# Layernorm emitted in small steps, norm checks lagged over a three-deep square buffer, and q/k stores moved to the GpSimd queue

A Trainium2 kernel in raw Bass, reviewed for correctness before it was run.

## The reference

~~~python
import numpy as np
import jax
import jax.numpy as jnp
def _softmax(x, axis=-1):
    return jax.nn.softmax(x, axis=axis)
def _gelu(x):
    return jax.nn.gelu(x, approximate=True)
def _silu(x):
    return jax.nn.silu(x)
def _sigmoid(x):
    return jax.nn.sigmoid(x)
def _layernorm(x, axis=-1, eps=1e-05):
    m = jnp.mean(x, axis=axis, keepdims=True)
    v = jnp.var(x, axis=axis, keepdims=True)
    return (x - m) / jnp.sqrt(v + eps)
def _scatter_add(tgt, idx, src, axis=0):
    return tgt.at[idx].add(src)
def _segment_sum(src, seg, n):
    return jax.ops.segment_sum(src, seg, n)
kernel_name = 'mk_seq_preln_d1_jaxref_r2_746ca2'
def setup_inputs(seed: int=0):
    np.random.seed(seed)
    _w = jnp.asarray
    def _L0_attn_setup():
        import jax, jax.numpy as jnp
        import numpy as np
        B, S, E, H = (2, 1024, 512, 16)
        HD = E // H
        LAMBDA_INIT = 0.8
        EPS = 1e-06
        key = jax.random.key(seed)
        ks = jax.random.split(key, 8)
        return {'x': jax.random.normal(ks[0], (B, S, E), dtype=jnp.float32), 'w_qkv': jax.random.normal(ks[1], (E, 3 * E), dtype=jnp.float32) * E ** (-0.5), 'wo': jax.random.normal(ks[2], (E, E), dtype=jnp.float32) * E ** (-0.5), 'lambda_q1': jax.random.normal(ks[3], (HD,), dtype=jnp.float32) * 0.1, 'lambda_q2': jax.random.normal(ks[4], (HD,), dtype=jnp.float32) * 0.1, 'lambda_k1': jax.random.normal(ks[5], (HD,), dtype=jnp.float32) * 0.1, 'lambda_k2': jax.random.normal(ks[6], (HD,), dtype=jnp.float32) * 0.1, 'norm_w': jnp.ones((H, HD), dtype=jnp.float32)}
    _L0_attn_in = _L0_attn_setup()
    def _L0_ffn_setup():
        import jax, jax.numpy as jnp
        import numpy as np
        def _bitlinear(x, w_latent):
            scale = jax.lax.stop_gradient(jnp.clip(jnp.mean(jnp.abs(w_latent), axis=1, keepdims=True), 1e-05, None))
            tern = jnp.clip(jnp.round(w_latent / scale), -1.0, 1.0)
            w = w_latent + jax.lax.stop_gradient(tern - w_latent)
            return x @ (w * scale).T
        key = jax.random.key(seed)
        ks = jax.random.split(key, 6)
        dim, hidden, rank = (512, 2048, 16)
        B, S = (4, 2048)
        x = jax.random.normal(ks[0], (B, S, dim), dtype=jnp.float32)
        w_fc = 0.02 * jax.random.normal(ks[1], (hidden, dim), dtype=jnp.float32)
        w_proj = 0.02 * jax.random.normal(ks[2], (dim, hidden), dtype=jnp.float32)
        u = 0.02 * jax.random.normal(ks[3], (hidden, rank), dtype=jnp.float32)
        v = 0.02 * jax.random.normal(ks[4], (rank, dim), dtype=jnp.float32)
        fast_b = jax.random.normal(ks[5], (rank, rank), dtype=jnp.float32)
        gate = jnp.float32(0.05)
        return {'x': x, 'fast_b': fast_b, 'w_fc': w_fc, 'w_proj': w_proj, 'u': u, 'v': v, 'gate': gate}
    _L0_ffn_in = _L0_ffn_setup()
    _d = {'L0_attn_x': _L0_attn_in['x'], 'L0_attn_w_qkv': _L0_attn_in['w_qkv'], 'L0_attn_wo': _L0_attn_in['wo'], 'L0_attn_lambda_q1': _L0_attn_in['lambda_q1'], 'L0_attn_lambda_q2': _L0_attn_in['lambda_q2'], 'L0_attn_lambda_k1': _L0_attn_in['lambda_k1'], 'L0_attn_lambda_k2': _L0_attn_in['lambda_k2'], 'L0_attn_norm_w': _L0_attn_in['norm_w'], 'L0_ffn_fast_b': _L0_ffn_in['fast_b'], 'L0_ffn_w_fc': _L0_ffn_in['w_fc'], 'L0_ffn_w_proj': _L0_ffn_in['w_proj'], 'L0_ffn_u': _L0_ffn_in['u'], 'L0_ffn_v': _L0_ffn_in['v'], 'L0_ffn_gate': _L0_ffn_in['gate']}
    _x0 = _d['L0_attn_x']
    _d['L0_attn_x'] = jax.random.normal(jax.random.fold_in(jax.random.key(seed), 1), (8, 1024, 512), dtype=_x0.dtype)
    del _x0
    return _d
def reference(L0_attn_x, L0_attn_w_qkv, L0_attn_wo, L0_attn_lambda_q1, L0_attn_lambda_q2, L0_attn_lambda_k1, L0_attn_lambda_k2, L0_attn_norm_w, L0_ffn_fast_b, L0_ffn_w_fc, L0_ffn_w_proj, L0_ffn_u, L0_ffn_v, L0_ffn_gate):
    def _L0_attn_ref(x, w_qkv, wo, lambda_q1, lambda_q2, lambda_k1, lambda_k2, norm_w):
        import jax, jax.numpy as jnp
        import numpy as np
        B, S, E, H = (2, 1024, 512, 16)
        HD = E // H
        LAMBDA_INIT = 0.8
        EPS = 1e-06
        b, s, e = x.shape
        qkv = x @ w_qkv
        q, k, v = jnp.split(qkv, 3, axis=-1)
        def to_heads(t):
            return t.reshape(b, s, H, HD).transpose(0, 2, 1, 3)
        q, k, v = (to_heads(q), to_heads(k), to_heads(v))
        q1, q2 = jnp.split(q, 2, axis=-1)
        k1, k2 = jnp.split(k, 2, axis=-1)
        scale = 1.0 / jnp.sqrt(jnp.asarray(HD, dtype=x.dtype))
        a1 = jax.nn.softmax(jnp.einsum('bhsd,bhtd->bhst', q1, k1) * scale, axis=-1)
        a2 = jax.nn.softmax(jnp.einsum('bhsd,bhtd->bhst', q2, k2) * scale, axis=-1)
        lam = jnp.exp(jnp.dot(lambda_q1, lambda_k1)) - jnp.exp(jnp.dot(lambda_q2, lambda_k2)) + LAMBDA_INIT
        a = a1 - lam * a2
        out = jnp.einsum('bhst,bhtd->bhsd', a, v)
        rms = jnp.sqrt(jnp.mean(out * out, axis=-1, keepdims=True) + EPS)
        out_n = out / rms * norm_w[None, :, None, :] * (1.0 - LAMBDA_INIT)
        out_cat = out_n.reshape(b, H * s, HD)
        out_final = out_cat.transpose(0, 2, 1).reshape(b, s, e)
        return out_final @ wo
    def _L0_ffn_ref(x, fast_b, w_fc, w_proj, u, v, gate):
        import jax, jax.numpy as jnp
        import numpy as np
        def _bitlinear(x, w_latent):
            scale = jax.lax.stop_gradient(jnp.clip(jnp.mean(jnp.abs(w_latent), axis=1, keepdims=True), 1e-05, None))
            tern = jnp.clip(jnp.round(w_latent / scale), -1.0, 1.0)
            w = w_latent + jax.lax.stop_gradient(tern - w_latent)
            return x @ (w * scale).T
        h = _bitlinear(x, w_fc) + gate * (x @ v.T @ fast_b.T @ u.T)
        r = jnp.maximum(h, 0.0)
        return _bitlinear(r * r, w_proj)
    x = L0_attn_x
    x = x + _L0_attn_ref(_layernorm(x, axis=-1), L0_attn_w_qkv, L0_attn_wo, L0_attn_lambda_q1, L0_attn_lambda_q2, L0_attn_lambda_k1, L0_attn_lambda_k2, L0_attn_norm_w)
    x = x + _L0_ffn_ref(_layernorm(x, axis=-1), L0_ffn_fast_b, L0_ffn_w_fc, L0_ffn_w_proj, L0_ffn_u, L0_ffn_v, L0_ffn_gate)
    return x
_drawn_inputs = setup_inputs
def setup_inputs(seed=0):
    import zlib
    import numpy as np
    out = dict(_drawn_inputs(seed))
    spreads = {'L0_attn_norm_w': (1.0, 0.2)}
    factors = {'L0_attn_lambda_q1': 2.892,
     'L0_attn_lambda_k1': 5.667,
     'L0_attn_lambda_k2': 3.179,
     'L0_ffn_fast_b': 8.0,
     'L0_ffn_u': 8.0,
     'L0_ffn_v': 8.0}
    for name, (base, spread) in spreads.items():
        noise = np.random.default_rng([zlib.crc32(name.encode()), seed]).standard_normal(out[name].shape)
        drawn = base * np.exp(spread * noise) if base else spread * noise
        out[name] = jnp.asarray(drawn.astype(out[name].dtype))
    for name, factor in factors.items():
        out[name] = (out[name] * factor).astype(out[name].dtype)
    return out
~~~

## The kernel before

This version passed the check below.

Parts that the change does not touch are left out, as marked.

~~~python
import numpy as np
import concourse.bass as bass
from concourse import mybir
from contextlib import ExitStack
F32 = mybir.dt.float32
FR = mybir.dt.float32r
BF16 = mybir.dt.bfloat16
I32 = mybir.dt.int32
ALU = mybir.AluOpType
ACT = mybir.ActivationFunctionType
AX = mybir.AxisListType
B, S, E, H, HD = 8, 1024, 512, 16, 32
HID, RANK = 2048, 16
NP = H // 2
SCALE = float(1.0 / np.sqrt(np.float32(HD)))
LAMBDA_INIT = 0.8
RING = 2
NPB = 4
LAG = 2
SAFE = 32.0
class Queues:
    ENGINES = ("tensor", "scalar", "vector", "gpsimd", "sync")
# ... lines 23 to 27 left out
    def sem(self, name):
        s = self.ctx.enter_context(self.nc.semaphore(name))
        self.value[name] = 0
        return (name, s)
    def op(self, engine, fn, waits=(), tok=False):
        sem = self.done[engine] if tok else None
        self.items[engine].append((fn, [w for w in waits if w is not None], sem, 1))
        if tok:
            self.value[sem[0]] += 1
            return (sem, self.value[sem[0]])
        return None
    def dma(self, engine, sem, dst, src, waits=(), **how):
        self.items[engine].append((lambda e: e.dma_start(dst, src, **how), [w for w in waits if w is not None], sem, 16))
        self.value[sem[0]] += 16
        return (sem, self.value[sem[0]])
# ... lines 43 to 49 left out
    def play(self, block):
        at = {"tensor": block.tensor, "scalar": block.scalar, "vector": block.vector, "gpsimd": block.gpsimd,
              "sync": block.sync}
        def body(name):
            def run(eng):
                seen = {}
                for fn, waits, sem, inc in self.items[name]:
                    for (wname, wsem), v in waits:
                        if seen.get(wname, 0) < v:
                            eng.wait_ge(wsem, v)
# ... lines 60 to 63 left out
                    if sem is not None:
                        ins.then_inc(sem[1], inc)
            at[name](run)
        for name in self.ENGINES:
            body(name)
def build(nc, x, wqkv, wo, lq1, lq2, lk1, lk2, norm_w, fast_b, w_fc, w_proj, u, v, gate, out):
    x2d = nc.dram_tensor("x2_scratch", [B * S, E], F32, kind="Internal").ap()
    qsc = nc.dram_tensor("q_scratch", [2, 4, 8, 3, 16, S], BF16, kind="Internal").ap()
    ksc = nc.dram_tensor("k_scratch", [2, 4, 8, 3, 16, S], BF16, kind="Internal").ap()
    with ExitStack() as top:
        Q = Queues(nc, top)
        op, dma = Q.op, Q.dma
        ps = top.enter_context(nc.psum_tensor("ps", [128, 8, 512], F32))
        def sbuf(ctx, name, shape, dt=F32):
            return ctx.enter_context(nc.sbuf_tensor(name, shape, dt))
        ident = sbuf(top, "ident", [128, 128])
        small = sbuf(top, "small", [128, 64])
        ind = sbuf(top, "ind", [128, 8])
        eps5, eps6, neglam, gatec = small[:, 0:1], small[:, 1:2], small[:, 2:3], small[:, 3:4]
        op("scalar", lambda e: (e.preload_act_table_set("natural_log_exp_and_others"), None)[1])
        t_c0 = [op("gpsimd", lambda e: e.memset(ident[:], 0.0), tok=True),
                op("gpsimd", lambda e: e.memset(ind[:], 1.0), tok=True)]
        t_ident = op("gpsimd", lambda e: e.affine_select(out=ident[:], in_=ident[:], compare_op=ALU.not_equal, fill=1.0,
                     base=0, pattern=[[-1, 128]], channel_multiplier=1), [t_c0[0]], tok=True)
        t_i1 = op("gpsimd", lambda e: e.affine_select(out=ind[:], in_=ind[:], compare_op=ALU.is_ge, fill=0.0,
                  base=0, pattern=[[-16, 8]], channel_multiplier=1), [t_c0[1]], tok=True)
        t_ind = op("gpsimd", lambda e: e.affine_select(out=ind[:], in_=ind[:], compare_op=ALU.is_ge, fill=0.0,
                   base=15, pattern=[[16, 8]], channel_multiplier=-1), [t_i1], tok=True)
        t_eps = [op("gpsimd", lambda e: e.memset(eps5, 1e-5), tok=True),
                 op("gpsimd", lambda e: e.memset(eps6, 1e-6), tok=True)]
        s_small = Q.sem("s_small")
        t_gate = dma("sync", s_small, gatec, gate.partition_broadcast(128))
        ln_prev = []
        def layernorm(xin, xout, mv, st6, rs, ln_t, n, waits, wout=()):
            t = []
            for i in range(n):
                t.append(op("vector", lambda e, i=i: e.bn_stats(st6[:, i, :], xin[:, i, :]), [*waits, *ln_prev], tok=True))
            for i in range(n):
                a = op("vector", lambda e, i=i: e.bn_aggr(mv[:, i, :], st6[:, i, :]), [t[i]], tok=True)
            var = mv[:, 0:n, 1]
            l1 = op("scalar", lambda e: e.activation(ln_t[:, 0:n], var, ACT.Ln, bias=eps5), [a] + t_eps, tok=True)
            l2 = op("scalar", lambda e: e.activation(rs[:, 0:n], ln_t[:, 0:n], ACT.Exp, scale=-0.5), [l1], tok=True)
            h = ln_t[:, 8:8 + n]
            g = ln_t[:, 16:16 + n]
            c1 = op("vector", lambda e: e.tensor_tensor(h, rs[:, 0:n], rs[:, 0:n], ALU.mult), [l2], tok=True)
            c2 = op("vector", lambda e: e.tensor_scalar(g, var, 1e-5, -0.5, ALU.add, ALU.mult), [a], tok=True)
            c3 = op("vector", lambda e: e.tensor_tensor(h, h, g, ALU.mult), [c1, c2], tok=True)
            c4 = op("vector", lambda e: e.scalar_tensor_tensor(out=rs[:, 8:8 + n], in0=h, scalar=1.5, in1=rs[:, 0:n],
                    op0=ALU.add, op1=ALU.mult), [c3], tok=True)
            for i in range(n):
                last = op("vector", lambda e, i=i: e.tensor_scalar(xout[:, i, :], xin[:, i, :], mv[:, i, 0:1],
                          rs[:, 8 + i:9 + i], ALU.subtract, ALU.mult), [c4, *wout], tok=True)
            ln_prev[:] = [last]
            return last
        with ExitStack() as g1:
            wqh = sbuf(g1, "wqh", [128, 4, 3 * E], FR)
            wql = sbuf(g1, "wql", [128, 4, 3 * E], FR)
            woh = sbuf(g1, "woh", [128, 4, E], FR)
            wol = sbuf(g1, "wol", [128, 4, E], FR)
            qst = sbuf(g1, "qst", [128, RING, 4, S], BF16)
            kst = sbuf(g1, "kst", [128, RING, 4, S], BF16)
            vt = sbuf(g1, "vt", [128, 8, E])
            acc = sbuf(g1, "acc", [128, 2, 2 * S])
            xin = sbuf(g1, "xin", [128, 4, E])
            xth = sbuf(g1, "xth", [128, 4, 512], FR)
            xtl = sbuf(g1, "xtl", [128, 4, 512], FR)
            rl = sbuf(g1, "rl", [128, 2, E])
            ot = sbuf(g1, "ot", [128, E])
            sq = sbuf(g1, "sq", [128, E])
            oth = sbuf(g1, "oth", [128, 4, 128], FR)
            otl = sbuf(g1, "otl", [128, 4, 128], FR)
            xr = sbuf(g1, "xr", [128, E])
            sqb = sbuf(g1, "sqb", [128, 2, E], BF16)
            indb = sbuf(g1, "indb", [128, 8], BF16)
            blk = sbuf(g1, "blk", [128, 128])
            ones = sbuf(g1, "ones", [128, 32])
            nw = sbuf(g1, "nw", [128, NP])
            mx = sbuf(g1, "mx", [128, 128])
            mh = sbuf(g1, "mh", [32, 3, 128], BF16)
            mr = sbuf(g1, "mr", [32, 128])
            mv = sbuf(g1, "mv", [128, 4, 2])
            st6 = sbuf(g1, "st6", [128, 4, 6])
            rs = sbuf(g1, "rs", [128, 16])
            ln_t = sbuf(g1, "ln_t", [128, 24])
            nmx = sbuf(g1, "nmx", [8, 40])
            fl = sbuf(g1, "fl", [1, 1], I32)
            lam = sbuf(g1, "lam", [128, 4, HD])
            with ExitStack() as al:
                pr = sbuf(al, "pr", [128, NPB, 2, S])
            with ExitStack() as al:
                hml = sbuf(al, "hml", [128, 4, 3, 512], BF16)
                r1 = sbuf(al, "r1", [128, 2, 512])
            with ExitStack() as al:
# ... lines 157 to 159 left out
            s_x = Q.sem("s_x")
            s_hml = [Q.sem(f"s_hml{i}") for i in range(4)]
            s_ring = [Q.sem(f"s_ring{i}") for i in range(RING)]
            s_mh = Q.sem("s_mh")
# ... lines 164 to 167 left out
            def x_chunk(b, c):
                return x[b, c * 512:(c + 1) * 512, :].rearrange("(t p) e -> p t e", p=128)
            t_x = dma("sync", s_x, xin[:], x_chunk(0, 0))
            wqk = wqkv.rearrange("(k p) n -> p k n", p=128)
# ... lines 172 to 182 left out
            t_woh = op("scalar", lambda e: e.activation(woh[:], wst[:, :, 0:E], ACT.Copy), [t_w2], tok=True)
            t_wol = op("vector", lambda e: e.tensor_tensor(wol[:], wst[:, :, 0:E], woh[:], ALU.subtract), [t_woh], tok=True)
            dt_ = small[:, 8:16]
            tl = [op("vector", lambda e, i=i: e.tensor_tensor(lam[:, 2 * i, :], lam[:, 2 * i, :], lam[:, 2 * i + 1, :],
                     ALU.mult), [t_nw], tok=True) for i in range(2)]
            tl = [op("vector", lambda e, i=i: e.tensor_reduce(dt_[:, i:i + 1], lam[:, 2 * i, :], AX.X, ALU.add),
                     [tl[i]], tok=True) for i in range(2)]
            t_le = op("scalar", lambda e: e.activation(dt_[:, 2:4], dt_[:, 0:2], ACT.Exp), tl, tok=True)
            t_ld = op("vector", lambda e: e.tensor_tensor(dt_[:, 4:5], dt_[:, 3:4], dt_[:, 2:3], ALU.subtract), [t_le], tok=True)
            t_lam = op("vector", lambda e: e.tensor_scalar(neglam, dt_[:, 4:5], -LAMBDA_INIT, None, ALU.add), [t_ld], tok=True)
            t_nw = op("vector", lambda e: e.tensor_scalar(nw[:], nw[:], 1.0 - LAMBDA_INIT, None, ALU.mult), [t_nw], tok=True)
            t_indb = op("vector", lambda e: e.tensor_copy(indb[:], ind[:]), [t_ind], tok=True)
            tc = [op("vector", lambda e: e.memset(blk[:], 0.0), tok=True),
                  op("vector", lambda e: e.memset(ones[:], 1.0), tok=True),
# ... lines 197 to 201 left out
            bank = {i: [] for i in range(8)}
            p_free = [[t_wol, t_woh] for _ in range(NPB)]
            d1_free = [t_wol, t_woh]
            acc_free = [[], []]
            ring_free = [[] for _ in range(RING)]
            hml_free = [[] for _ in range(4)]
            vt_free = []
            mh_free = []
            r_free = [[], []]
            xr_free = []
            sq_free = []
            ot_free = []
            ot_w = []
            r1_free = [[], []]
            ott_free = []
            sqb_free = [[], []]
            xin_free = []
            xt_free = []
            xt_tok = {}
            events = {}
            slot = [0]
            dense = [True]
            def at(delay, fn):
                events.setdefault(slot[0] + delay, []).append(fn)
            def tick():
                if dense[0]:
                    filler()
                for fn in events.pop(slot[0], []):
                    fn()
                slot[0] += 1
            fill = []
# ... lines 233 to 235 left out
            def with_bank(bk, fn):
                if not busy[bk]:
                    busy[bk] = True
                    return fn(bk)
                at(1, lambda: with_bank(bk, fn))
            def read(bk, toks):
                bank[bk] = toks
                busy[bk] = False
            def filler():
                if urgent:
                    urgent.pop(0)()
                elif fill:
                    fill.pop(0)()
            reg = {}
            def turn(k, bk, t_ln, early):
# ... lines 251 to 254 left out
                def out():
                    a = op("scalar", lambda e: e.activation(xth[:, k, :], ps[:, bk, :], ACT.Copy), [t, *xt_free], tok=True)
                    d = op("vector", lambda e: e.tensor_tensor(xtl[:, k, :], ps[:, bk, :], xth[:, k, :], ALU.subtract),
                           [a, *xt_free], tok=True)
                    xt_tok[k] = d
                    xin_free[:] = [t]
                    read(bk, [a, d])
                    if early and k < 3:
                        with_bank(6, lambda b6: fill.append(lambda: turn(k + 1, b6, t_ln, True)))
                if early:
                    at(1, out)
                else:
                    out()
            def project(dst, mcol, lhs, waits):
                n = 0
                for k in range(4):
                    for w, xx in ((wqh, xth), (wql, xth), (wqh, xtl)):
                        if lhs == "w":
                            f = lambda e, k=k, w=w, xx=xx, n=n: e.matmul(
                                dst, w[:, k, mcol:mcol + 128], xx[:, k, :], start=(n == 0), stop=(n == 11))
                        else:
                            f = lambda e, k=k, w=w, xx=xx, n=n: e.matmul(
                                dst, xx[:, k, lhs * 128:(lhs + 1) * 128], w[:, k, mcol:mcol + 512],
                                start=(n == 0), stop=(n == 11))
                        t = op("tensor", f, [*waits, xt_tok[k]], tok=(n == 11))
                        n += 1
                return t
            mcount = [0]
            vcount = [0]
            def qk_tile(b, c, m):
                i = mcount[0]
                mcount[0] += 1
                bk = i % 4
                t = project(ps[:, bk, :], m * 128, "w", [t_wl, *bank[bk]])
                hb, rb_ = i % 4, i % 2
                p = ps[:, bk, :]
                h_, m_, l_ = (hml[:, hb, j, :] for j in range(3))
                a = op("scalar", lambda e: e.activation(h_, p, ACT.Copy), [t, *hml_free[hb], *d1_free], tok=True)
                d1 = op("vector", lambda e: e.tensor_tensor(r1[:, rb_, :], p, h_, ALU.subtract), [a, *d1_free, *r1_free[rb_]], tok=True)
                d2 = op("vector", lambda e: e.tensor_copy(m_, r1[:, rb_, :]), [d1], tok=True)
                d3 = op("vector", lambda e: e.tensor_tensor(l_, r1[:, rb_, :], m_, ALU.subtract), [d2], tok=True)
                bank[bk] = [a, d1]
                r1_free[rb_] = [d3]
                g = op("gpsimd", lambda e: e.tensor_tensor(sqb[:, rb_, :], h_, h_, ALU.mult), [a, *sqb_free[rb_]], tok=True)
                sc = (qsc if m < 4 else ksc)[b % 2, m % 4]
                order = (0, 1, 2) if m < 4 else (2, 1, 0)
                for cc, part in enumerate(order):
                    td = dma("sync", s_hml[hb], sc[:, cc, :, c * 512:(c + 1) * 512], hml[:, hb, part, :], [a, d3])
                hml_free[hb] = [td, g]
                nb = 4
                def norms():
                    tn = op("tensor", lambda e: e.matmul(ps[0:8, nb, :], indb[:], sqb[:, rb_, :], start=True, stop=True),
                            [g, t_indb, *bank[nb]], tok=True)
                    dn = op("vector", lambda e: e.tensor_reduce(nmx[0:8, c * 8 + m:c * 8 + m + 1], ps[0:8, nb, :], AX.X,
                            ALU.max), [tn], tok=True)
                    bank[nb] = [dn]
                    sqb_free[rb_] = [tn]
                    return dn
                return norms, td
            def v_tile(c, st):
                i = mcount[0]
                mcount[0] += 1
                bk = i % 4
                t = project(ps[:, bk, :], 2 * E, st, [t_wl, *bank[bk]])
                a = op("scalar", lambda e: e.activation(vt[:, c * 4 + st, :], ps[:, bk, :], ACT.Copy),
                       [t, *vt_free], tok=True)
                bank[bk] = [a]
                return t, a
            def flag(t_n):
                a = op("vector", lambda e: e.tensor_tensor(nmx[:, 16:24], nmx[:, 0:8], nmx[:, 8:16], ALU.max), [t_n], tok=True)
                a = op("vector", lambda e: e.tensor_tensor(nmx[:, 24:28], nmx[:, 16:20], nmx[:, 20:24], ALU.mult), [a], tok=True)
                a = op("vector", lambda e: e.tensor_scalar(nmx[:, 28:32], nmx[:, 24:28], (SAFE / SCALE) ** 2, None,
                       ALU.is_gt), [a], tok=True)
                a = op("vector", lambda e: e.tensor_reduce(nmx[:, 32:33], nmx[:, 28:32], AX.X, ALU.max), [a], tok=True)
                t = op("tensor", lambda e: e.matmul(ps[0:1, 4, 0:1], nmx[0:8, 32:33], ones[0:8, 0:1], start=True, stop=True),
                       [a, t_ones, *bank[4]], tok=True)
                d = op("vector", lambda e: e.tensor_copy(fl[:], ps[0:1, 4, 0:1]), [t], tok=True)
# ... lines 332 to 334 left out
                def load(name):
                    def fn(e):
                        reg[name] = e.value_load(fl[0:1, 0:1], min_val=0, max_val=8)
                    return fn
                op("tensor", load("tensor"), [d])
                op("vector", load("vector"), [d])
                return z
            def load_pair(b, q, t_sc):
                r = (b * NP + q) % RING
# ... lines 344 to 351 left out
                return t
            def shift_pair(b, q, t_zero, t_stack, t_act):
                r = (b * NP + q) % RING
                base_pe, base_dve = Q.value["s_gpe"], Q.value["s_gdve"]
# ... lines 356 to 376 left out
                def dve(e):
                    with e.If(reg["vector"] > 0):
# ... lines 379 to 384 left out
                        e.wait_ge(spe, base_pe + 33)
                        e.tensor_scalar(mh[:, 0, :], ps[0:32, 0, 0:128], -1.0, None, ALU.mult).then_inc(sdve, 1)
                        e.wait_ge(sdve, base_dve + 33)
                        e.scalar_tensor_tensor(out=mr[:], in0=ps[0:32, 0, 0:128], scalar=-1.0, in1=mh[:, 0, :],
                                               op0=ALU.mult, op1=ALU.subtract).then_inc(sdve, 1)
                        e.wait_ge(sdve, base_dve + 34)
                        e.tensor_copy(mh[:, 1, :], mr[:]).then_inc(sdve, 1)
                        e.wait_ge(sdve, base_dve + 35)
                        e.tensor_tensor(mh[:, 2, :], mr[:], mh[:, 1, :], ALU.subtract).then_inc(sdve, 1)
                    with e.Else():
                        e.sem_inc(sdve, n_dve)
# ... lines 396 to 404 left out
            def post_half(b, p, j, t_pv, t_acc):
# ... lines 406 to 479 left out
                def p_hl():
# ... lines 481 to 486 left out
                    assert pairs_out[0] == b * NP + p
                    st["xr"] = dma("sync", s_xr, xr[:], x[b].rearrange("(d g) e -> g d e", g=32)[4 * p:4 * p + 4], xr_free)
                    at(2, lambda: with_bank(6, p_wo))
                def p_wo(a0):
                    st["bw"] = a0
                    todo = [(k, o_, w_) for k in range(4) for o_, w_ in ((oth, woh), (oth, wol), (otl, woh))]
                    def piece(m):
                        for n in (m, m + 1):
                            k, o_, w_ = todo[n]
                            t = op("tensor", lambda e, k=k, o_=o_, w_=w_, n=n: e.matmul(
                                ps[:, a0, :], o_[:, k, :], w_[:, k, :], start=(n == 0), stop=(n == 11)),
                                [st["hl"], t_wol] + (bank[a0] if n == 0 else []), tok=(n == 11))
                        if m == 10:
                            ott_free[:] = [t]
                            st["wo"] = t
                            at(1, p_x2)
                    for m in range(0, 12, 2):
                        fill.append(lambda m=m: piece(m))
                def p_x2():
                    rows = x2d[b * S:(b + 1) * S, :].rearrange("(d g) e -> g d e", g=32)[4 * p:4 * p + 4]
                    a0 = st["bw"]
                    d = op("vector", lambda e: e.tensor_tensor(xr[:], ps[:, a0, :], xr[:], ALU.add),
                           [st["wo"], st["xr"]], tok=True)
                    read(a0, [d])
                    t = dma("sync", s_x2, rows, xr[:], [d])
                    xr_free[:] = [t]
                    pairs_out[0] += 1
                at(2, lambda: with_bank(7, p_l))
            ln_tok = {}
            def prefetch_x(b, c):
                ln_tok["x"] = dma("sync", s_x, xin[:], x_chunk(b, c), xin_free)
            def prefetch_ln(b, c):
                ln_tok["ln"] = layernorm(xin, xin, mv, st6, rs, ln_t, 4, [ln_tok["x"]])
            ln_tok["x"] = t_x
            prefetch_ln(0, 0)
            for b in range(B):
                t_sc = {}
                pend = []
                t_n = None
                for c in range(2):
                    if c == 1 or b == 0:
                        for k in range(4):
                            turn(k, k, ln_tok["ln"], False)
                    if c == 0:
                        prefetch_x(b, 1)
                    for m in (0, 4, 1, 5, 2, 6, 3, 7):
                        nrm, td = qk_tile(b, c, m)
                        t_sc.setdefault(m % 4, []).append(td)
                        if c == 1 and m == 6:
                            tl_ = {q: load_pair(b, q, t_sc[0]) for q in range(RING)}
                        if pend:
                            t_n = pend.pop()()
                        pend.append(nrm)
                        if c == 0 and m == 5:
                            prefetch_ln(b, 1)
                        tick()
                    t_n = pend.pop()()
                    if c == 1:
                        t_zero = flag(t_n)
                    for st in range(4):
                        t_vp, t_va = v_tile(c, st)
                        tick()
                    xt_free[:] = [t_vp]
                d1_end = [t_vp] + [w for f in hml_free for w in f]
                for s in range(NPB):
                    p_free[s] = list(d1_end)
                dense[0] = False
                exp_tok = {}
                s_tok = [None, None]
                last_pv = [None]
                t_ring = {0: shift_pair(b, 0, t_zero, tl_[0], [])}
                if b + 1 < B:
                    prefetch_x(b + 1, 0)
                add_tok = [None]
                sum_tok = {}
                def pv(g, half):
                    q, j, t = g // 16, (g // 8) % 2, g % 8
                    sl = g % NPB
                    for c4 in range(4):
                        hh, ch = c4 // 2, c4 % 2
                        col, s0 = (2 * q + hh) * HD, 256 * half
                        tk = op("tensor", lambda e, c4=c4, hh=hh, ch=ch, col=col, t=t, j=j, sl=sl, s0=s0: e.matmul(
                            ps[32 * c4:32 * c4 + 32, 4 + j, s0:s0 + 256], vt[:, t, col:col + HD],
                            pr[:, sl, hh, ch * 512 + s0:ch * 512 + s0 + 256], start=(t == 0 and half == 0), stop=(t == 7),
                            skip_group_check=True),
                            [exp_tok[g], t_va] + (bank[4 + j] if t == 0 and half == 0 else []), tok=(c4 == 3))
                    if half == 0:
                        return
                    last_pv[0] = tk
                    p_free[sl].append(tk)
                    if t == 7:
                        post_half(b, q, j, tk, sum_tok[(q, j)])
                for g in range(16 * NP):
# ... lines 580 to 589 left out
                    def expo(hh, tk, sl=sl):
# ... lines 591 to 593 left out
                        bank[2 * hh + 1] = [a]
                        return a
                    t0 = score(0)
                    if g >= LAG:
# ... lines 598 to 605 left out
                    if t == 1:
                        d = op("vector", lambda e, j=j, s0=(g - 1) % NPB, s1=sl: e.tensor_tensor(
                            acc[:, j, :], pr[:, s0, :, :].rearrange("p a n -> p (a n)"),
                            pr[:, s1, :, :].rearrange("p a n -> p (a n)"), ALU.add), [exp_tok[g], *acc_free[j]], tok=True)
                        p_free[(g - 1) % NPB].append(d)
                        p_free[sl].append(d)
                        add_tok[0] = d
                    elif t > 1:
                        d = op("vector", lambda e, j=j, s1=sl: e.tensor_tensor(
                            acc[:, j, :], acc[:, j, :], pr[:, s1, :, :].rearrange("p a n -> p (a n)"), ALU.add),
                            [exp_tok[g], add_tok[0]], tok=True)
                        p_free[sl].append(d)
                        add_tok[0] = d
                    if t == 7:
                        sum_tok[(q, j)] = add_tok[0]
                    if g % 16 == 15:
                        ring_free[r] = [tS]
                        if q + RING < NP:
                            tl_[q + RING] = load_pair(b, q + RING, t_sc[(q + RING) // 2])
                    if g % 16 == 8 and q + 1 < NP:
                        t_ring[q + 1] = shift_pair(b, q + 1, t_zero, tl_[q + 1], [exp_tok[g]])
                    if b + 1 < B and g == 84:
                        prefetch_ln(b + 1, 0)
                    if b + 1 < B and g == 92:
                        with_bank(6, lambda b6: fill.append(lambda: turn(0, b6, ln_tok["ln"], True)))
                    tick()
                for i in range(LAG):
                    pv(16 * NP - LAG + i, 0)
                    pv(16 * NP - LAG + i, 1)
                dense[0] = True
                vt_free[:] = [last_pv[0]]
                d1_free = [last_pv[0], add_tok[0]]
            while events or fill or urgent:
                tick()
            Q.fence([(s_x2, Q.value["s_x2"])])
        with ExitStack() as g2:
            tT = sbuf(g2, "tT", [128, 4, HID], FR)
            tP = sbuf(g2, "tP", [128, 16, E], FR)
            w2s = sbuf(g2, "w2s", [128, HID], FR)
# ... lines 645 to 648 left out
            scp = sbuf(g2, "scp", [128, 4, 4])
            mv2 = sbuf(g2, "mv2", [128, 4, 2])
            st62 = sbuf(g2, "st62", [128, 4, 6])
            rs2 = sbuf(g2, "rs2", [128, 16])
            ln2 = sbuf(g2, "ln2", [128, 24])
            with ExitStack() as al:
                wf = sbuf(al, "wf", [128, 2, HID])
# ... lines 656 to 787 left out
            for k in range(4):
                tk = op("tensor", lambda e, k=k: e.transpose(ps[:, 4, k * 128:(k + 1) * 128], vrep[:, k * 128:(k + 1) * 128],
                        ident[:]), [t_fb, *bank[4]], tok=(k == 3))
            vsrc = ps[:, 4, :].rearrange("p (k n) -> p k n", k=4)
            a = op("scalar", lambda e: e.activation(vth[:], vsrc, ACT.Copy), [tk], tok=True)
            t_vt = op("vector", lambda e: e.tensor_tensor(vtl[:], vsrc, vth[:], ALU.subtract), [a], tok=True)
            bank[4] = [a, t_vt]
            Q.fence()
            NB2 = B * S // 512
            bank = {i: [] for i in range(8)}
            x2_free = [[], []]
            xn_free = []
            y_free = [[], []]
            zt_free = [[], []]
            zq_free = []
            rb_free = [[], []]
            sb_free = [[], []]
            hid_free = [[], [], []]
            fo_free = [[], []]
            cnt = {"h": 0, "o": 0}
            x2tok = {}
            lntok = {}
            ytok = {}
            ztok = {}
            def load_rows(n):
                bf = n % 2
                x2tok[n] = dma("sync", s_x2l[bf], x2[:, bf, :, :],
                               x2d[n * 512:(n + 1) * 512, :].rearrange("(t p) e -> p t e", p=128), x2_free[bf])
            def norm_rows(n):
                lntok[n] = layernorm(x2[:, n % 2], xn, mv2, st62, rs2, ln2, 4, [x2tok[n]], xn_free)
            def turn_rows(n, k):
                bf, bk = n % 2, 6 + k % 2
                for st in range(4):
                    tk = op("tensor", lambda e, st=st, k=k, bk=bk: e.transpose(
                        ps[:, bk, st * 128:(st + 1) * 128], xn[:, st, k * 128:(k + 1) * 128], ident[:]),
                        [lntok[n], *bank[bk]], tok=(st == 3))
                a = op("scalar", lambda e: e.activation(yh[:, bf, k, :], ps[:, bk, :], ACT.Copy), [tk, *y_free[bf]], tok=True)
                d = op("vector", lambda e: e.tensor_tensor(yl[:, bf, k, :], ps[:, bk, :], yh[:, bf, k, :], ALU.subtract),
                       [a, *y_free[bf]], tok=True)
                bank[bk] = [a, d]
                xn_free[:] = [tk]
                ytok[n] = d
            def low_rank(n):
                bf = n % 2
                i = 0
                for k in range(4):
                    for w_, y_ in ((vth, yh), (vtl, yh), (vth, yl)):
                        tk = op("tensor", lambda e, k=k, w_=w_, y_=y_, i=i: e.matmul(
                            ps[:, 6, :], w_[:, k, :], y_[:, bf, k, :], start=(i == 0), stop=(i == 11)),
                            [ytok[n], *bank[6]], tok=(i == 11))
                        i += 1
                a1 = op("scalar", lambda e: e.activation(zt[0:64, bf, :], ps[0:64, 6, :], ACT.Copy), [tk, *zt_free[bf]], tok=True)
                a2 = op("scalar", lambda e: e.activation(zq[64:128, :], ps[64:128, 6, :], ACT.Copy), [tk, *zq_free], tok=True)
                d = op("vector", lambda e: e.tensor_tensor(zt[64:128, bf, :], ps[64:128, 6, :], zq[64:128, :], ALU.subtract),
                       [a2, *zt_free[bf]], tok=True)
                zq_free[:] = [d]
                bank[6] = [a1, d]
                ztok[n] = [a1, d]
            def up(n, i):
# ... lines 847 to 868 left out
                if i == 15:
                    y_free[bf] = [tk]
                    zt_free[bf] = [tk]
                return d, r3
            def down(n, i, hid):
                t_h, r3 = hid
                for rt in range(4):
                    for part, h_ in enumerate((hh_, hl_)):
                        tk = op("tensor", lambda e, rt=rt, h_=h_, part=part: e.matmul(
                            ps[:, rt, :], h_[:, r3, rt * 128:(rt + 1) * 128], tP[:, i, :],
                            start=(i == 0 and part == 0), stop=(i == 15 and part == 1)),
                            [t_h] + (bank[rt] if i == 0 else []), tok=(part == 1 and (rt == 3 or i == 15)))
                    if i == 15:
                        finish(n, rt, tk)
                hid_free[r3] = [tk]
            def finish(n, rt, tk):
                bf = n % 2
                o = cnt["o"] % 2
                cnt["o"] += 1
                d = op("vector", lambda e: e.tensor_tensor(fo[:, o, :], ps[:, rt, :], prow[:], ALU.mult), [tk, *fo_free[o]], tok=True)
                bank[rt] = [d]
                d = op("vector", lambda e: e.tensor_tensor(fo[:, o, :], fo[:, o, :], x2[:, bf, rt, :], ALU.add), [d], tok=True)
                rows = n * 512 + rt * 128
                fo_free[o] = [dma("sync", s_out[o], out_rows[rows:rows + 128, :], fo[:, o, :], [d])]
                if rt == 3:
                    x2_free[bf] = [d]
                    if n + 2 < NB2:
                        load_rows(n + 2)
            out_rows = out.rearrange("b s e -> (b s) e")
            load_rows(0)
            load_rows(1)
            norm_rows(0)
            for k in range(4):
                turn_rows(0, k)
            low_rank(0)
            prev = None
            for n in range(NB2):
                for i in range(16):
                    hid = up(n, i)
                    if prev is not None:
                        down(*prev)
                    prev = (n, i, hid)
                    if n + 1 < NB2:
                        if i == 3:
                            norm_rows(n + 1)
                        if 7 <= i < 11:
                            turn_rows(n + 1, i - 7)
                        if i == 12:
                            low_rank(n + 1)
            down(*prev)
            op("sync", None, [fo_free[0][0], fo_free[1][0]])
        with nc.Block() as block:
            Q.play(block)
_INS = ['L0_attn_x', 'L0_attn_w_qkv', 'L0_attn_wo', 'L0_attn_lambda_q1', 'L0_attn_lambda_q2', 'L0_attn_lambda_k1',
        'L0_attn_lambda_k2', 'L0_attn_norm_w', 'L0_ffn_fast_b', 'L0_ffn_w_fc', 'L0_ffn_w_proj', 'L0_ffn_u', 'L0_ffn_v',
        'L0_ffn_gate']
_OUTS = [((B, S, E), 'float32')]
def kernel(**inputs):
    import numpy as _np
    import concourse.bacc as _bacc
# ... lines 929 to 932 left out
    for name in _INS:
        a = _np.ascontiguousarray(inputs[name])
        arrays[f"in_{name}_dram"] = a
        args.append(nc.dram_tensor(f"in_{name}_dram", a.shape, _mybir.dt.from_np(a.dtype), kind="ExternalInput").ap())
    for i, (shape, dtype) in enumerate(_OUTS):
        dt = _mybir.dt.from_np(_np.dtype(dtype))
        args.append(nc.dram_tensor(f"out_{i}_dram", shape, dt, kind="ExternalOutput").ap())
    build(nc, *args)
    r = _run(nc, [arrays], core_ids=[0])
    got = tuple(r.results[0][f"out_{i}_dram"] for i in range(len(_OUTS)))
    return got[0]
~~~

## The change

The change spreads the layernorm work so that it no longer lands on VectorE and ScalarE as one block. `layernorm` now returns ten small steps, which callers interleave with V projections, attention slots or FFN trips. The per-tile norm matmuls run two tiles late, with a third `sqb` buffer, and the last ones and `flag` move between the V tiles, so TensorE does not wait on GpSimd. The q/k scratch stores move from the sync queue to the GpSimd queue, so they no longer queue with the ring loads.

~~~diff
--- before.py
+++ after.py
@@ -93,29 +93,36 @@
                  op("gpsimd", lambda e: e.memset(eps6, 1e-6), tok=True)]
         s_small = Q.sem("s_small")
         t_gate = dma("sync", s_small, gatec, gate.partition_broadcast(128))
         ln_prev = []
-        def layernorm(xin, xout, mv, st6, rs, ln_t, n, waits, wout=()):
+        def layernorm(xin, xout, mv, st6, rs, ln_t, n, waits, put, wout=()):
             t = []
-            for i in range(n):
-                t.append(op("vector", lambda e, i=i: e.bn_stats(st6[:, i, :], xin[:, i, :]), [*waits, *ln_prev], tok=True))
-            for i in range(n):
-                a = op("vector", lambda e, i=i: e.bn_aggr(mv[:, i, :], st6[:, i, :]), [t[i]], tok=True)
             var = mv[:, 0:n, 1]
-            l1 = op("scalar", lambda e: e.activation(ln_t[:, 0:n], var, ACT.Ln, bias=eps5), [a] + t_eps, tok=True)
-            l2 = op("scalar", lambda e: e.activation(rs[:, 0:n], ln_t[:, 0:n], ACT.Exp, scale=-0.5), [l1], tok=True)
             h = ln_t[:, 8:8 + n]
             g = ln_t[:, 16:16 + n]
-            c1 = op("vector", lambda e: e.tensor_tensor(h, rs[:, 0:n], rs[:, 0:n], ALU.mult), [l2], tok=True)
-            c2 = op("vector", lambda e: e.tensor_scalar(g, var, 1e-5, -0.5, ALU.add, ALU.mult), [a], tok=True)
-            c3 = op("vector", lambda e: e.tensor_tensor(h, h, g, ALU.mult), [c1, c2], tok=True)
-            c4 = op("vector", lambda e: e.scalar_tensor_tensor(out=rs[:, 8:8 + n], in0=h, scalar=1.5, in1=rs[:, 0:n],
-                    op0=ALU.add, op1=ALU.mult), [c3], tok=True)
-            for i in range(n):
-                last = op("vector", lambda e, i=i: e.tensor_scalar(xout[:, i, :], xin[:, i, :], mv[:, i, 0:1],
-                          rs[:, 8 + i:9 + i], ALU.subtract, ALU.mult), [c4, *wout], tok=True)
-            ln_prev[:] = [last]
-            return last
+            def stats(i):
+                t.append(op("vector", lambda e: e.bn_stats(st6[:, i, :], xin[:, i, :]), [*waits, *ln_prev], tok=True))
+            def scale():
+                for i in range(n):
+                    a = op("vector", lambda e, i=i: e.bn_aggr(mv[:, i, :], st6[:, i, :]), [t[i]], tok=True)
+                l1 = op("scalar", lambda e: e.activation(ln_t[:, 0:n], var, ACT.Ln, bias=eps5), [a] + t_eps, tok=True)
+                l2 = op("scalar", lambda e: e.activation(rs[:, 0:n], ln_t[:, 0:n], ACT.Exp, scale=-0.5), [l1], tok=True)
+                t[:] = [a, l2]
+            def newton():
+                a, l2 = t
+                c1 = op("vector", lambda e: e.tensor_tensor(h, rs[:, 0:n], rs[:, 0:n], ALU.mult), [l2], tok=True)
+                c2 = op("vector", lambda e: e.tensor_scalar(g, var, 1e-5, -0.5, ALU.add, ALU.mult), [a], tok=True)
+                c3 = op("vector", lambda e: e.tensor_tensor(h, h, g, ALU.mult), [c1, c2], tok=True)
+                c4 = op("vector", lambda e: e.scalar_tensor_tensor(out=rs[:, 8:8 + n], in0=h, scalar=1.5, in1=rs[:, 0:n],
+                        op0=ALU.add, op1=ALU.mult), [c3], tok=True)
+                t[:] = [c4]
+            def apply(i):
+                last = op("vector", lambda e: e.tensor_scalar(xout[:, i, :], xin[:, i, :], mv[:, i, 0:1],
+                          rs[:, 8 + i:9 + i], ALU.subtract, ALU.mult), [t[0], *wout], tok=True)
+                if i == n - 1:
+                    ln_prev[:] = [last]
+                    put(last)
+            return [lambda i=i: stats(i) for i in range(n)] + [scale, newton] + [lambda i=i: apply(i) for i in range(n)]
         with ExitStack() as g1:
             wqh = sbuf(g1, "wqh", [128, 4, 3 * E], FR)
             wql = sbuf(g1, "wql", [128, 4, 3 * E], FR)
             woh = sbuf(g1, "woh", [128, 4, E], FR)
@@ -132,9 +139,9 @@
             sq = sbuf(g1, "sq", [128, E])
             oth = sbuf(g1, "oth", [128, 4, 128], FR)
             otl = sbuf(g1, "otl", [128, 4, 128], FR)
             xr = sbuf(g1, "xr", [128, E])
-            sqb = sbuf(g1, "sqb", [128, 2, E], BF16)
+            sqb = sbuf(g1, "sqb", [128, 3, E], BF16)
             indb = sbuf(g1, "indb", [128, 8], BF16)
             blk = sbuf(g1, "blk", [128, 128])
             ones = sbuf(g1, "ones", [128, 32])
             nw = sbuf(g1, "nw", [128, NP])
@@ -213,9 +220,9 @@
             ot_free = []
             ot_w = []
             r1_free = [[], []]
             ott_free = []
-            sqb_free = [[], []]
+            sqb_free = [[], [], []]
             xin_free = []
             xt_free = []
             xt_tok = {}
             events = {}
@@ -285,31 +292,31 @@
                 i = mcount[0]
                 mcount[0] += 1
                 bk = i % 4
                 t = project(ps[:, bk, :], m * 128, "w", [t_wl, *bank[bk]])
-                hb, rb_ = i % 4, i % 2
+                hb, rb_, qb = i % 4, i % 2, i % 3
                 p = ps[:, bk, :]
                 h_, m_, l_ = (hml[:, hb, j, :] for j in range(3))
                 a = op("scalar", lambda e: e.activation(h_, p, ACT.Copy), [t, *hml_free[hb], *d1_free], tok=True)
                 d1 = op("vector", lambda e: e.tensor_tensor(r1[:, rb_, :], p, h_, ALU.subtract), [a, *d1_free, *r1_free[rb_]], tok=True)
                 d2 = op("vector", lambda e: e.tensor_copy(m_, r1[:, rb_, :]), [d1], tok=True)
                 d3 = op("vector", lambda e: e.tensor_tensor(l_, r1[:, rb_, :], m_, ALU.subtract), [d2], tok=True)
                 bank[bk] = [a, d1]
                 r1_free[rb_] = [d3]
-                g = op("gpsimd", lambda e: e.tensor_tensor(sqb[:, rb_, :], h_, h_, ALU.mult), [a, *sqb_free[rb_]], tok=True)
+                g = op("gpsimd", lambda e: e.tensor_tensor(sqb[:, qb, :], h_, h_, ALU.mult), [a, *sqb_free[qb]], tok=True)
                 sc = (qsc if m < 4 else ksc)[b % 2, m % 4]
                 order = (0, 1, 2) if m < 4 else (2, 1, 0)
                 for cc, part in enumerate(order):
-                    td = dma("sync", s_hml[hb], sc[:, cc, :, c * 512:(c + 1) * 512], hml[:, hb, part, :], [a, d3])
+                    td = dma("gpsimd", s_hml[hb], sc[:, cc, :, c * 512:(c + 1) * 512], hml[:, hb, part, :], [a, d3])
                 hml_free[hb] = [td, g]
                 nb = 4
                 def norms():
-                    tn = op("tensor", lambda e: e.matmul(ps[0:8, nb, :], indb[:], sqb[:, rb_, :], start=True, stop=True),
+                    tn = op("tensor", lambda e: e.matmul(ps[0:8, nb, :], indb[:], sqb[:, qb, :], start=True, stop=True),
                             [g, t_indb, *bank[nb]], tok=True)
                     dn = op("vector", lambda e: e.tensor_reduce(nmx[0:8, c * 8 + m:c * 8 + m + 1], ps[0:8, nb, :], AX.X,
                             ALU.max), [tn], tok=True)
                     bank[nb] = [dn]
-                    sqb_free[rb_] = [tn]
+                    sqb_free[qb] = [tn]
                     return dn
                 return norms, td
             def v_tile(c, st):
                 i = mcount[0]
@@ -515,11 +522,12 @@
             ln_tok = {}
             def prefetch_x(b, c):
                 ln_tok["x"] = dma("sync", s_x, xin[:], x_chunk(b, c), xin_free)
             def prefetch_ln(b, c):
-                ln_tok["ln"] = layernorm(xin, xin, mv, st6, rs, ln_t, 4, [ln_tok["x"]])
+                return layernorm(xin, xin, mv, st6, rs, ln_t, 4, [ln_tok["x"]], lambda t: ln_tok.update(ln=t))
             ln_tok["x"] = t_x
-            prefetch_ln(0, 0)
+            for step in prefetch_ln(0, 0):
+                step()
             for b in range(B):
                 t_sc = {}
                 pend = []
                 t_n = None
@@ -533,19 +541,24 @@
                         nrm, td = qk_tile(b, c, m)
                         t_sc.setdefault(m % 4, []).append(td)
                         if c == 1 and m == 6:
                             tl_ = {q: load_pair(b, q, t_sc[0]) for q in range(RING)}
-                        if pend:
-                            t_n = pend.pop()()
                         pend.append(nrm)
-                        if c == 0 and m == 5:
-                            prefetch_ln(b, 1)
+                        if len(pend) > 2:
+                            pend.pop(0)()
                         tick()
-                    t_n = pend.pop()()
-                    if c == 1:
-                        t_zero = flag(t_n)
+                    if c == 0:
+                        steps = prefetch_ln(b, 1)
                     for st in range(4):
                         t_vp, t_va = v_tile(c, st)
+                        if pend:
+                            t_n = pend.pop(0)()
+                        if c == 0:
+                            for step in steps[:3]:
+                                step()
+                            steps = steps[3:]
+                        if c == 1 and st == 2:
+                            t_zero = flag(t_n)
                         tick()
                     xt_free[:] = [t_vp]
                 d1_end = [t_vp] + [w for f in hml_free for w in f]
                 for s in range(NPB):
@@ -623,11 +636,12 @@
                         if q + RING < NP:
                             tl_[q + RING] = load_pair(b, q + RING, t_sc[(q + RING) // 2])
                     if g % 16 == 8 and q + 1 < NP:
                         t_ring[q + 1] = shift_pair(b, q + 1, t_zero, tl_[q + 1], [exp_tok[g]])
-                    if b + 1 < B and g == 84:
-                        prefetch_ln(b + 1, 0)
-                    if b + 1 < B and g == 92:
+                    if b + 1 < B and g == 64:
+                        for n, step in enumerate(prefetch_ln(b + 1, 0)):
+                            at(2 * n, step)
+                    if b + 1 < B and g == 88:
                         with_bank(6, lambda b6: fill.append(lambda: turn(0, b6, ln_tok["ln"], True)))
                     tick()
                 for i in range(LAG):
                     pv(16 * NP - LAG + i, 0)
@@ -813,9 +827,9 @@
                 bf = n % 2
                 x2tok[n] = dma("sync", s_x2l[bf], x2[:, bf, :, :],
                                x2d[n * 512:(n + 1) * 512, :].rearrange("(t p) e -> p t e", p=128), x2_free[bf])
             def norm_rows(n):
-                lntok[n] = layernorm(x2[:, n % 2], xn, mv2, st62, rs2, ln2, 4, [x2tok[n]], xn_free)
+                return layernorm(x2[:, n % 2], xn, mv2, st62, rs2, ln2, 4, [x2tok[n]], lambda t: lntok.update({n: t}), xn_free)
             def turn_rows(n, k):
                 bf, bk = n % 2, 6 + k % 2
                 for st in range(4):
                     tk = op("tensor", lambda e, st=st, k=k, bk=bk: e.transpose(
@@ -896,9 +910,10 @@
                         load_rows(n + 2)
             out_rows = out.rearrange("b s e -> (b s) e")
             load_rows(0)
             load_rows(1)
-            norm_rows(0)
+            for step in norm_rows(0):
+                step()
             for k in range(4):
                 turn_rows(0, k)
             low_rank(0)
             prev = None
@@ -908,10 +923,13 @@
                     if prev is not None:
                         down(*prev)
                     prev = (n, i, hid)
                     if n + 1 < NB2:
-                        if i == 3:
-                            norm_rows(n + 1)
+                        if i == 0:
+                            steps = norm_rows(n + 1)
+                        for step in steps[:2]:
+                            step()
+                        steps = steps[2:]
                         if 7 <= i < 11:
                             turn_rows(n + 1, i - 7)
                         if i == 12:
                             low_rank(n + 1)
~~~

## The check

The check is the build for the chip, then a run in the instruction-level simulator with its race detector on. The run must end, and the outputs must be finite and agree with the reference within bounds. The ways it can end:

A. it passes
B. a data race: two accesses to the same memory (SBUF, PSUM or DRAM) that nothing orders, a PSUM bank conflict among them
C. a semaphore race: a wait that different increments can meet, or an increment or clear that is not ordered with a wait and can change what the wait sees
D. deadlock or hang: instructions wait on each other for ever, whether the build finds the cycle, the simulator stops, or the run times out
E. NaN or inf turns up in an output or on the way
F. wrong values: finite, but they differ from the reference by more than the check allows
G. a read of memory that was never written or still holds another tile's data, or an access out of bounds
H. the build refuses the kernel: no space, an operand or instruction that the hardware rules do not allow, or a check of the builder such as low-precision accumulation
I. the chip stops the program with an error

## The review, before the run

**`sqb`, three buffers, lag two.** GpSimd writes `sqb[:, qb, :]` after `[a, *sqb_free[qb]]`; TensorE reads it in `norms()`, which then sets `sqb_free[qb] = [tn]`. Tile i+3 reuses the buffer, so `norms` of tile i must be emitted before then.
- Tile 2 makes `len(pend)` 3 and pops norm 0; tile 3 then waits on tn0. The pattern holds through tile 7, which waits on tn4.
- Norms 6 and 7 are left and are popped at `st` 0 and 1.
- Each `c` advances `mcount` by 8+4=12, a multiple of 3, so the next chunk starts at `qb` 0 with `sqb_free[0]=[tn6]`. Safe.

**`flag`.** It runs at `st == 2`, after norm 7 at `st == 1`. `t_n` is the last `dn`; VectorE's count is in order, so all 16 `nmx` columns are done. Bank 4 is chained by `*bank[nb]` and `bank[nb] = [dn]`. The register loads still precede `shift_pair`.

**Stores on GpSimd.** Each waits on `[a, d3]`, covering all three `hml` parts.
- Every `s_hml[hb]` increment comes from this one site, so no semaphore mixes queues. Three stores add 48, and consumers wait for the full total. The next use of that semaphore sits behind `hml_free[hb] = [td, g]`.
- `load_pair` takes the `td` tokens. At `m == 6` in `c == 1`, `t_sc[0]` already holds its four.
- `qsc[b % 2]` is rewritten at b+2. Those stores follow `a`, which waits on `d1_free` (last PV and last add), which follows all scores and hence the ring loads of batch b. Sync queue order was never the guard.
- `pr` overlays `hml` and `r1`. `d1_end` still carries every `hml_free` token, and a finished store implies `d3`, the last reader of `r1`.
- No cast, rows of 1 KiB, 128 partitions: a legal plain DMA on that queue.

**Layernorm steps.** `t` holds four stats tokens, then `[a, l2]`, then `[c4]`, each consumed in that order. `ln_prev` is read when a stats step runs and is set at the final apply, so `st6`, `mv`, `rs` and `ln_t` keep their guards.
- Chunk 1: 3+3+3+1 steps over four V tiles, finished before `turn(k, k, ln_tok["ln"], False)`.
- Next batch: steps at slots g=64, 66, …, 82; the turn request comes at 88 and reads `ln_tok["ln"]` late. `xin`'s load is issued just before the g loop.
- FFN: two steps per trip, i=0..4, before `turn_rows` at i=7. At i=0 of every block after the first, `down(*prev)` has already called `load_rows` for the block wanted, and for the first block `load_rows(1)` runs before the loop, so `x2tok[n + 1]` exists. `wout` is the list `xn_free` itself, unpacked at apply time and updated in place.

**Deadlock.** The visible token waits name work emitted earlier, so emission order is a valid order. GpSimd blocking on `d3` closes no cycle.

**Space.** The visible first-phase tensors total about 210,068 bytes per partition, the extra 1,024 included. The Trainium skill's SBUF page gives about 208 KiB usable, which is 212,992. It fits.

**Numerics.** The arithmetic is the same; only its order of issue moves.

**Least trusted place.** The early turns now ask for bank 6 at g=88 instead of 92. Four chained turns take roughly eight slots and can delay `p_wo`. A long delay would trip `assert pairs_out[0] == b * NP + p` in the next pair's `p_hl`. `post_half` for pair 4 starts near g=81 and `p_l` near 83, and the sum, norm, transpose and split stages come before `p_wo`. If `p_wo` wants the bank near 92, it starts near 97 and `p_x2` lands near 104, ahead of the next `p_hl` near 106. The middle of that chain is not shown, so this is the thinnest margin. The turns themselves are requested four slots earlier than before, and they finish before the next batch.

A 0.81, B 0.06, C 0.02, D 0.02, E 0.01, F 0.02, G 0.01, H 0.04, I 0.01

Forecast: A

## The result

The version passed the check.

## Which parts matter

Each of these was run through the same check:

- the change without its part at lines 298 to 306 (from `g = op("gpsimd", lambda e: e.tensor_tensor(sqb[:, rb_, :], h_, h_, ALU`) of the kernel before: failed with a data race ("RaceCondition: Single-core race (core 0) / WRITE(sqb) without proper synchronization with prior op READ(sqb) which is PE instruction #53, but this WRITE is only synchronized with PE instructions through #52. / Prior Instruction I-114 :  PE Matmult wait:S[s_gpsimd]>=8 out=[dt.float32@ps_set+2048:[[4096, 8], [1, 512]]] in=[dt.bfloat16@sqb_set:[[1536, 128], [1, 512]], dt.bfloat16@indb_set:[[8, 128], [1, 8]]] start_tensor_calc=True stop_tensor_calc=True tile_size=(128, 32) tile_position=(0, 0)  update:S[s_tensor]++1")

## Why

**The squares and their late reader.** This is the place that a run decides. GpSimd fills `sqb[:, qb, :]` and waits for `[a, *sqb_free[qb]]`. TensorE reads that buffer in `norms()`, which waits on `g` and then sets `sqb_free[qb] = [tn]`.

A token can guard a write only if it was issued before that write was emitted. With `if len(pend) > 2`, norm 0 is emitted after `qk_tile` of tile 2. Tile 3 is the first to reuse buffer 0, and by then `sqb_free[0]` holds `tn` of tile 0. Each chunk adds 8 + 4 = 12 to `mcount`, a multiple of three, so the rotation carries over chunks and batches.

The run without lines 298 to 306 puts the index `rb_ = i % 2` back in the square and in the matmul, while the lag of two stays. Tile 2 then writes buffer 0 while `sqb_free[0]` is still empty, because norm 0 comes later in the code. The simulator reports a WRITE of `sqb` against PE instruction #53, synchronised only through #52.

The numbers agree with tile 0 of the first chunk:
- The visible setup gives GpSimd seven tokens, so the first square is the eighth, and the quoted reader has `wait:S[s_gpsimd]>=8`.
- If each `turn` issues four transposes, as `turn_rows` does, sixteen transposes and three projections of twelve matmuls make 52. Norm 0 is then #53.
- The write knows TensorE through #52 because it waits on `a`, which waits on `t`, the last matmul of tile 2's projection.

That variant keeps `sqb_free[qb] = [tn]`, so its guard list and its buffer also disagree. Tile 2 does not need that mismatch to fail, since no norm has been issued by then. A third buffer without the matching index would therefore not have been enough.

**The flag.** The last two norms are popped at `st` 0 and 1, and `flag` runs at `st == 2`. All sixteen columns of `nmx` are written before `nmx[:, 0:8]` and `nmx[:, 8:16]` are read. Calling `flag` at `st == 0` would read the last column before its norm had written it. Not run.

**The stores on the GpSimd queue.** They wait on `[a, d3]`. All increments of `s_hml[hb]` come from this one site, and later tiles wait on `hml_free[hb] = [td, g]`. `load_pair` and `d1_end` take tokens, so no visible order rests on the old queue; the body of `load_pair` is not shown. The failed run moved the stores back to `sync` too, but its message concerns `sqb` only, so it says nothing on the choice of queue.

**The layernorm steps.** The list `t` is refilled in the order in which the steps consume it. The ten steps of the next batch are emitted at slots 64 to 82, and the turn is requested at 88 and reads `ln_tok["ln"]` late. A turn emitted before the last apply at slot 82 would pick up the previous chunk's token. Not run. In the second phase, two steps per trip end at `i == 4`, and the first `turn_rows` comes at `i == 7`.

**Bank 6.** The pass shows that `assert pairs_out[0] == b * NP + p` held while the code was emitted. It does not show by how many slots.

The evidence does not settle whether the queue move, the earlier slots or the step split are each needed for the pass. Only the part with the buffer index, which also holds the queue move, was taken out.

## On a chip

The pass covers values and ordering in the simulator, not speed. The Trainium skill's DMA page says that descriptors for DMAs issued from GpSimd are written by its own cores, and the SBUF page says that VectorE's two-port modes hold this up, so whether the moved stores gain time is open; no chip run is shown.

## The review in hindsight

The forecast was right. The step that decided it was "Tile i+3 reuses the buffer, so `norms` of tile i must be emitted before then", followed by counting that tile 2 pops norm 0 and tile 3 then waits on tn0. The run with the two-deep index fails at exactly that reuse, one tile too early.

The review also closed the wrap of `mcount` at 12 per chunk, the sixteen columns before `flag`, and the slot order 82 before 88. None of these needed a run.

Its least trusted place was the bank 6 margin before the `pairs_out` assert. The pass shows that the assert held. The slot estimates there stay unconfirmed, since the middle of that chain is not shown, as the review itself said. No real flaw appears in the steps that carried the forecast.

## What to carry to other kernels

When a reader is delayed by n tiles, count the buffers against the emission order: the release token must already exist when the writer of the same slot is emitted. Here a lag of two with the reader emitted after the new write needs three buffers, and the two-buffer index raced at the first reuse. Change the index in the write, the read and the release list together.
